# A change to a kernel

A Trainium2 kernel in Tile for eight cores. Each change is traced through the code before it is run; then its result is given, and at the end why.

## The inputs

From the reference program:

~~~python
kernel_name = 'mk_macaron_d1_jaxref_r8_01b902'
~~~

The reference program's inputs, by name, type and shape, before any split over the cores:

~~~text
L0_attn_x: bfloat16 [1, 1024, 256]
L0_attn_ln1_g: bfloat16 [256]
L0_attn_ln1_b: bfloat16 [256]
L0_attn_ln2_g: bfloat16 [256]
L0_attn_ln2_b: bfloat16 [256]
L0_attn_tm_g: bfloat16 [256]
L0_attn_tm_b: bfloat16 [256]
L0_attn_time_decay: bfloat16 [256]
L0_attn_time_first: bfloat16 [256]
L0_attn_Wk: bfloat16 [256, 256]
L0_attn_Wv: bfloat16 [256, 256]
L0_attn_Wr: bfloat16 [256, 256]
L0_attn_Wo: bfloat16 [256, 256]
L0_attn_bo: bfloat16 [256]
L0_attn_cm_g: bfloat16 [256]
L0_attn_cm_b: bfloat16 [256]
L0_attn_Wck: bfloat16 [256, 1024]
L0_attn_Wcv: bfloat16 [1024, 256]
L0_attn_Wcr: bfloat16 [256, 256]
L0_ffn_norm1_w: bfloat16 [256]
L0_ffn_norm2_w: bfloat16 [256]
L0_ffn_wq: bfloat16 [256, 2048]
L0_ffn_wk: bfloat16 [256, 512]
L0_ffn_wv: bfloat16 [256, 512]
L0_ffn_wo: bfloat16 [2048, 256]
L0_ffn_gate_w: bfloat16 [256, 8]
L0_ffn_w1: bfloat16 [8, 256, 512]
L0_ffn_w3: bfloat16 [8, 256, 512]
L0_ffn_w2: bfloat16 [8, 512, 256]
~~~

## The kernel

This version passes the check below.

~~~python
import numpy as np
from concourse import mybir, bass
import concourse.tile as tile
AF = mybir.ActivationFunctionType
OP = mybir.AluOpType
AX = mybir.AxisListType
BF = mybir.dt.bfloat16
F32 = mybir.dt.float32
F32R = mybir.dt.float32r
F16 = mybir.dt.float16
GROUPS = [list(range(8))]
ALL = ("core_a", "core_b", "hbm")
PAIR = ("core_a", "core_b")
def input_shard_spec():
    return {
        "L0_ffn_wq": (None, ALL),
        "L0_ffn_wk": (None, PAIR),
        "L0_ffn_wv": (None, PAIR),
    }
def _rope_tables():
    hd, s, theta = 128, 1024, 1000000.0
    inv = 1.0 / theta ** (np.arange(0, hd, 2, dtype=np.float32) / hd)
    ang = np.arange(s, dtype=np.float32)[None, :] * inv[:, None].astype(np.float32)
    g = float(hd) ** -0.25
    c = np.cos(ang) * g
    sn = np.sin(ang) * g
    return (
        np.concatenate([c, c], 0).astype(np.float32),
        np.concatenate([-sn, sn], 0).astype(np.float32),
    )
def _core_table():
    t = np.zeros((8, 136), np.float32)
    for r in range(8):
        t[r, :128] = 1023 - (128 * r + np.arange(128))
        if r < 7:
            t[r, 128 + r + 1] = 1.0
    return t
def kernel(tc, ins, outs):
    nc = tc.nc
    out = outs[0]
    P = "L0_ffn_"
    A = "L0_attn_"
    from contextlib import ExitStack
    with ExitStack() as es:
        W = es.enter_context(tc.sbuf_pool(name="w", bufs=1))
        T = es.enter_context(tc.sbuf_pool(name="t", bufs=2))
        PS = es.enter_context(tc.psum_pool(name="ps", bufs=2))
        def big(shape, dt=F32):
            return PS.tile(shape, dt, name="big", tag="big", bufs=2)
        def sm(shape, dt=F32, tag="ev"):
            return PS.tile(shape, dt, name=tag, tag=tag, bufs=3 if tag == "ev" else 1)
        junk = W.tile([1, 1], F32, name="junk")
        def table(func, after):
            nc.scalar.activation(junk[:], after, func)
        def warm(lhsT, rhs, n):
            wps = big([128, 512])
            for _ in range(n):
                nc.tensor.matmul(wps[:, :rhs.shape[-1]], lhsT=lhsT, rhs=rhs, start=True, stop=True)
        x8 = W.tile([128, 8, 256], BF, name="x8", tag="tok8")
        x_src = ins[A + "x"][0, :, :].rearrange("(t p) f -> p t f", p=128)
        wk = W.tile([128, 2, 128], BF, name="wk")
        wq = W.tile([128, 2, 256], BF, name="wq")
        wv = W.tile([128, 2, 128], BF, name="wv")
        row1 = W.tile([1, 256], BF, name="row1")
        ct, st = _rope_tables()
        cosT = W.tile([128, 1024], F32, name="cosT")
        sinT = W.tile([128, 1024], F32, name="sinT")
        dct = nc.inline_tensor(ct, name="cos_tab")
        dst_ = nc.inline_tensor(st, name="sin_tab")
        def cols(w):
            return w.rearrange("(k p) c -> p k c", p=128)
        nc.sync.dma_start(out=x8[:, 0:2, :], in_=x_src[:, 0:2, :])
        nc.scalar.dma_start(out=x8[:, 2:4, :], in_=x_src[:, 2:4, :])
        nc.sync.dma_start(out=x8[:, 4:6, :], in_=x_src[:, 4:6, :])
        nc.scalar.dma_start(out=row1[:], in_=ins[P + "norm1_w"][None, :])
        nc.sync.dma_start(out=x8[:, 6:8, :], in_=x_src[:, 6:8, :])
        nc.scalar.dma_start(out=wk[:], in_=cols(ins[P + "wk"]))
        nc.sync.dma_start(out=wq[:], in_=cols(ins[P + "wq"]))
        nc.scalar.dma_start(out=wv[:], in_=cols(ins[P + "wv"]))
        for hf in range(2):
            hs = slice(512 * hf, 512 * hf + 512)
            nc.sync.dma_start(out=cosT[:, hs], in_=dct[:, hs])
            nc.sync.dma_start(out=sinT[:, hs], in_=dst_[:, hs])
        x_in = W.tile([128, 256], BF, name="x_in")
        percore = W.tile([128, 136], F32, name="percore")
        wo = W.tile([128, 16, 256], BF, name="wo")
        gate_b = W.tile([128, 2, 8], BF, name="gate_b")
        w1 = [W.tile([128, 2, 512], BF, name=f"w1_{e}") for e in range(8)]
        w3 = [W.tile([128, 2, 512], BF, name=f"w3_{e}") for e in range(8)]
        w2 = [W.tile([128, 4, 256], BF, name=f"w2_{e}") for e in range(8)]
        SB = {n: W.tile([128, kt, c], BF, name=n) for n, kt, c in (("Wv", 2, 256), ("Wr", 2, 256), ("Wo", 2, 256), ("Wck", 2, 1024), ("Wcv", 8, 256), ("Wcr", 2, 256))}
        Wv, Wr, Wo, Wck, Wcv, Wcr = (SB[n] for n in ("Wv", "Wr", "Wo", "Wck", "Wcv", "Wcr"))
        BC = {n: W.tile([128, 256], BF, name="bc_" + n) for n in ("ln1_g", "ln1_b", "ln2_g", "ln2_b")}
        g1b, b1b, g2b, b2b = (BC[n] for n in ("ln1_g", "ln1_b", "ln2_g", "ln2_b"))
        bo_row = W.tile([1, 256], BF, name="bo_row")
        rows = W.tile([8, 256], BF, name="rows")
        names = [P + "norm1_w", P + "norm2_w", A + "tm_g", A + "tm_b", A + "cm_g", A + "cm_b", A + "time_decay", A + "time_first"]
        def load_expert(e):
            nc.sync.dma_start(out=w1[e][:], in_=cols(ins[P + "w1"][e]))
            nc.sync.dma_start(out=w3[e][:], in_=cols(ins[P + "w3"][e]))
            nc.sync.dma_start(out=w2[e][:], in_=cols(ins[P + "w2"][e]))
        pid = nc.sync.partition_id()
        ctab = nc.inline_tensor(_core_table(), name="core_tab")
        nc.sync.dma_start(out=x_in[:], in_=ins[A + "x"][0, bass.ds(pid * 128, 128), :])
        nc.sync.dma_start(out=wo[:], in_=cols(ins[P + "wo"]))
        load_expert(0)
        nc.sync.dma_start(out=gate_b[:], in_=cols(ins[P + "gate_w"]))
        nc.sync.dma_start(out=percore[:], in_=ctab[bass.ds(pid, 1), :].to_broadcast([128, 136]))
        for i, n in enumerate(names):
            nc.sync.dma_start(out=rows[i:i + 1, :], in_=ins[n][None, :])
        nc.sync.dma_start(out=SB["Wr"][:], in_=cols(ins[A + "Wr"]))
        for e in range(1, 8):
            load_expert(e)
        for n, t in SB.items():
            if n != "Wr":
                nc.sync.dma_start(out=t[:], in_=cols(ins[A + n]))
        for n, t in BC.items():
            nc.sync.dma_start(out=t[:], in_=ins[A + n][None, :].to_broadcast([128, 256]))
        nc.sync.dma_start(out=bo_row[:], in_=ins[A + "bo"][None, :])
        identf = W.tile([128, 128], F32, name="identf")
        nc.gpsimd.memset(identf[:], 0.0)
        nc.gpsimd.affine_select(out=identf[:], in_=identf[:], compare_op=OP.not_equal, fill=1.0, base=0, pattern=[[-1, 128]], channel_multiplier=1)
        identr = W.tile([128, 128], F32R, name="identr")
        nc.gpsimd.tensor_copy(identr[:], identf[:])
        mhalf = W.tile([128, 1], F32, name="mhalf")
        nc.gpsimd.memset(mhalf[:], -0.5)
        mone = W.tile([128, 1], F32, name="mone")
        nc.gpsimd.memset(mone[:], -1.0)
        table(AF.Exp, mhalf[0:1, 0:1])
        maskb = W.tile([128, 128], BF, name="maskb")
        nc.gpsimd.memset(maskb[:], 0.0)
        nc.gpsimd.affine_select(out=maskb[:], in_=maskb[:], compare_op=OP.is_ge, fill=-1e30, base=0, pattern=[[-1, 128]], channel_multiplier=1)
        ident = W.tile([128, 128], F16, name="ident")
        identb = W.tile([128, 128], BF, name="identb")
        nc.gpsimd.tensor_copy(ident[:], identf[:])
        nc.gpsimd.tensor_copy(identb[:], identf[:])
        halfb = W.tile([1, 128], BF, name="halfb")
        nc.gpsimd.memset(halfb[:], 0.5)
        dumb = W.tile([128, 512], F16, name="dumb")
        nc.vector.memset(dumb[:], 0.0)
        vvs = W.tile([128, 8, 130], F16, name="vv")
        nc.gpsimd.memset(vvs[:, :, 128:130], 1.0)
        def two(tag, shape, dt):
            return [W.tile(shape, dt, name=f"{tag}{i}") for i in range(2)]
        warm(dumb[:, 0:128], dumb[:, 0:256], 15)
        def swapped(dst, src, heads, eng):
            d = dst[:].rearrange("p k (h two c) -> p (k h) two c", h=heads, two=2)
            q = src[:].rearrange("p k (h two c) -> p (k h) two c", h=heads, two=2)
            eng(d[:, :, 0, :], q[:, :, 1, :])
            eng(d[:, :, 1, :], q[:, :, 0, :])
        wkf = W.tile([128, 2, 128], F32R, name="wkf")
        wkrf = W.tile([128, 2, 128], F32R, name="wkrf")
        wqf = W.tile([128, 2, 256], F32R, name="wqf")
        wqrf = W.tile([128, 2, 256], F32R, name="wqrf")
        wvf = W.tile([128, 2, 128], F32R, name="wvf")
        nc.scalar.copy(wkf[:], wk[:])
        swapped(wkrf, wk, 1, nc.scalar.copy)
        wqr = W.tile([128, 2, 256], BF, name="wqr")
        wkr = W.tile([128, 2, 128], BF, name="wkr")
        wts = [(wqf, wqrf, wkf, wkrf, wvf), (wq, wqr, wk, wkr, wv)]
        row1f = W.tile([1, 256], F32, name="row1f")
        nc.scalar.copy(row1f[:], row1[:])
        v1ps = sm([128, 2])
        for k in range(2):
            nc.tensor.transpose(v1ps[:, k:k + 1], row1f[:, k * 128:(k + 1) * 128], identf[0:1, 0:1])
        vec1 = W.tile([128, 2], F32, name="vec1")
        nc.vector.tensor_copy(vec1[:], v1ps[:])
        vec = W.tile([128, 2, 8], F32, name="vec")
        N1, N2, TG, TB, CG, CB, TD, TF = range(8)
        gate_f = W.tile([128, 2, 8], F32, name="gate_f")
        omtf = W.tile([128, 2], F32, name="omtf")
        Wra = W.tile([128, 2, 256], F16, name="Wra")
        Wrb = W.tile([128, 2, 256], F16, name="Wrb")
        decT = W.tile([128, 2, 128], F32, name="decT")
        sel = percore[:, 128:136]
        def v(i, k):
            return vec[:, k, i:i + 1]
        def late_setup():
            rows_f = W.tile([8, 256], F32, name="rows_f")
            nc.gpsimd.tensor_copy(rows_f[:], rows[:])
            vps = sm([128, 2, 8])
            for k in range(2):
                nc.tensor.transpose(vps[:, k, :], rows_f[:, k * 128:(k + 1) * 128], identf[0:8, 0:8])
            nc.vector.tensor_copy(vec[:], vps[:])
            for k in range(2):
                nc.scalar.activation(decT[:, k, :], percore[:, 0:128], AF.Exp, scale=v(TD, k))
                nc.gpsimd.tensor_scalar(out=gate_f[:, k, :], in0=gate_b[:, k, :], scalar1=v(N2, k), scalar2=None, op0=OP.mult)
        cos16 = W.tile([128, 1024], F16, name="cos16")
        sin16 = W.tile([128, 1024], F16, name="sin16")
        def later_setup(marker):
            nc.gpsimd.tensor_copy(wqr[0:1, :, 0:1], marker)
            nc.gpsimd.tensor_copy(wkr[0:1, :, 0:1], marker)
            swapped(wqr, wq, 2, nc.gpsimd.tensor_copy)
            swapped(wkr, wk, 1, nc.gpsimd.tensor_copy)
            for t, f in ((cos16, cosT), (sin16, sinT)):
                nc.gpsimd.tensor_copy(t[0:1, 0:2], marker[:, :, 0])
                nc.gpsimd.tensor_copy(t[:], f[:])
            for t in (Wra, Wrb):
                nc.gpsimd.tensor_copy(t[0:1, :, 0:1], marker)
            nc.gpsimd.tensor_scalar(out=omtf[:], in0=vec[:, :, TF], scalar1=-1.0, scalar2=1.0, op0=OP.mult, op1=OP.add)
            for k in range(2):
                nc.gpsimd.tensor_scalar(out=Wra[:, k, :], in0=Wr[:, k, :], scalar1=v(TF, k), scalar2=None, op0=OP.mult)
                nc.gpsimd.tensor_scalar(out=Wrb[:, k, :], in0=Wr[:, k, :], scalar1=omtf[:, k:k + 1], scalar2=None, op0=OP.mult)
        def rpow(dst, src):
            return nc.gpsimd.tensor_tensor(out=dst, in0=src, in1=mhalf[:].to_broadcast(list(src.shape)), op=OP.pow)
        def stats(src):
            s6 = T.tile([128, 6], F32, name="s6")
            nc.vector.bn_stats(s6[:], src)
            mv = T.tile([128, 2], F32, name="mv")
            nc.vector.bn_aggr(mv[:], s6[:])
            return mv
        def rstd(var, mul, add):
            e = T.tile([128, 1], F32, name="rs_e")
            nc.vector.tensor_scalar(out=e[:], in0=var, scalar1=mul, scalar2=add, op0=OP.mult, op1=OP.add)
            r = T.tile([128, 1], F32, name="rs_r", bufs=4)
            rpow(r[:], e[:])
            return r
        def norm_to(dst, src, mv, r):
            nc.vector.tensor_scalar(out=dst, in0=src, scalar1=mv[:, 0:1], scalar2=r[:], op0=OP.subtract, op1=OP.mult)
        IDS = {F32: identf, F32R: identr, F16: ident}
        def transpose2(src, dt):
            res = []
            for k in range(2):
                ps = sm([128, 128], dt, tag=("ev", "sH")[k])
                nc.tensor.transpose(ps[:], src[:, k * 128:(k + 1) * 128], IDS[dt][:])
                res.append(ps)
            return res
        def warm_after(mm, n):
            with tc.issue_after(mm.ins):
                warm(dumb[:, 0:128], dumb[:], n)
        def gather(dst, src):
            with tc.collective(replica_groups=GROUPS, shared_outs=[dst], sems=1) as cc:
                inc = cc.remote_dma_broadcast_einops(dst, src, remote_sem=cc.sems[0], repeat="R p f -> S p R f")
                cc.wait_inc(cc.sems[0], inc, acquire=[dst])
        def alltoall(dst, src):
            with tc.collective(replica_groups=GROUPS, shared_outs=[dst], sems=1) as cc:
                inc = cc.remote_dma_broadcast_einops(dst, src, remote_sem=cc.sems[0], rearrange="R p (S f) -> S p R f")
                cc.wait_inc(cc.sems[0], inc, acquire=[dst])
        norm_done = [None]
        def local_norm(xall):
            xn8s = [W.tile([128, 4, 256], F32R, name=f"xn8_{c}", tag=f"qT{c}") for c in range(2)]
            mv8 = W.tile([128, 8, 2], F32, name="mv8")
            rs, normed, pows = [], [None], []
            for c in range(2):
                cs = slice(4 * c, 4 * c + 4)
                for t in range(4 * c, 4 * c + 4):
                    s6 = T.tile([128, 6], F32, name="s68", bufs=4)
                    nc.vector.bn_stats(s6[:], x8[:, t, :])
                    nc.vector.bn_aggr(mv8[:, t, :], s6[:])
                e = T.tile([128, 4], F32, name="ln_e")
                nc.vector.tensor_scalar(out=e[:], in0=mv8[:, cs, 1], scalar1=1.0 + 1e-5, scalar2=1e-10, op0=OP.mult, op1=OP.add)
                r = T.tile([128, 4], F32, name="ln_r")
                last_pow = rpow(r[:], e[:])
                rs.append(r)
                pows.append(last_pow)
            with tc.issue_after(last_pow.ins):
                nc.gpsimd.tensor_copy(wvf[:], wv[:])
                swapped(wqrf, wq, 2, nc.gpsimd.tensor_copy)
            nc.vector.tensor_copy(wqf[:], wq[:])
            for c in range(2):
                cs = slice(4 * c, 4 * c + 4)
                r = rs[c]
                nb = T.tile([128, 4], F32, name="ln_nb")
                with tc.issue_after(normed[0].ins if c else pows[0].ins):
                    nc.vector.scalar_tensor_tensor(out=nb[:], in0=mv8[:, cs, 0], scalar=-1.0, in1=r[:], op0=OP.mult, op1=OP.mult)
                for i in range(4):
                    t = 4 * c + i
                    if i == 1 or c and i == 3:
                        nc.scalar.activation(xn8s[c][:, i, :], x8[:, t, :], AF.Identity, scale=r[:, i:i + 1], bias=nb[:, i:i + 1])
                    else:
                        normed[0] = nc.vector.tensor_scalar(out=xn8s[c][:, i, :], in0=x8[:, t, :], scalar1=r[:, i:i + 1], scalar2=nb[:, i:i + 1], op0=OP.mult, op1=OP.add)
                pts = [sm([128, 4, 128], F32R) if c else sm([128, 4, 128], F32R, tag=("ev", "sH")[k]) for k in range(2)]
                for i in range(4):
                    for k in range(2):
                        nc.tensor.transpose(pts[k][:, i, :], xn8s[c][:, i, 128 * k:128 * k + 128], identr[:])
                norm_done[0] = nc.vector.tensor_scalar(out=xall[:, cs, 0:128], in0=pts[0][:], scalar1=vec1[:, 0:1], scalar2=None, op0=OP.mult)
                nc.scalar.activation(xall[:, cs, 128:256], pts[1][:], AF.Copy, scale=vec1[:, 1:2])
        def ffn(xs, s):
            XD = F32R if s == 0 else F16
            xall = W.tile([128, 8, 256], XD, name=f"xall{s}", tag="xall")
            if s == 0:
                local_norm(xall)
            else:
                mv = stats(xs)
                r_n = rstd(mv[:, 1:2], 1.0 + 1e-5, 1e-10)
                xn = T.tile([128, 256], XD, name=f"xn{s}", bufs=1)
                norm_to(xn[:], xs, mv, r_n)
                ps = transpose2(xn[:], XD)
                xnT = W.tile([128, 256], XD, name=f"xnT{s}", tag="xnT")
                nc.vector.tensor_scalar(out=xnT[:, 0:128], in0=ps[0][:], scalar1=vec1[:, 0:1], scalar2=None, op0=OP.mult)
                nc.scalar.activation(xnT[:, 128:256], ps[1][:], AF.Copy, scale=vec1[:, 1:2])
                gather(xall[:], xnT[:])
                warm(xnT[:, 0:128], xnT[:], 9)
            h0 = W.tile([128, 256], F32, name=f"h0{s}", tag="h0")
            def residual():
                m = stats(xs) if s == 0 else mv
                norm_to(h0[:], xs, m, rstd(m[:, 1:2], 1.0, 1e-5))
            if s:
                residual()
            wq, wqr, wk, wkr, wv = wts[s]
            xk = [xall[:, :, k * 128:(k + 1) * 128] for k in range(2)]
            kT = W.tile([128, 1024], XD, name=f"kT{s}", tag="kT")
            qT = [W.tile([128, 1024], XD, name=f"qT{s}_{h}", tag=f"qT{h}") for h in range(2)]
            MD = F32 if s == 0 else F16
            cT, sT = (cosT, sinT) if s == 0 else (cos16, sin16)
            def proj(w, wr, dst, c, mode):
                pa, pb = sm([128, 512])[:], big([128, 512])[:]
                for pp, ww in ((pa, w), (pb, wr)):
                    for k in range(2):
                        nc.tensor.matmul(pp, lhsT=ww[k], rhs=xk[k][:, 4 * c:4 * c + 4, :], start=(k == 0), stop=(k == 1))
                cs = slice(512 * c, 512 * c + 512)
                m1 = T.tile([128, 512], MD, name=f"m1{s}", tag="m1")
                m2 = T.tile([128, 512], MD, name=f"m2{s}", tag="m2")
                nc.vector.tensor_mul(m1[:], pa, cT[:, cs])
                if mode == "act":
                    pbs = T.tile([128, 512], MD, name=f"pbs{s}", tag="pbs", bufs=2)
                    nc.scalar.copy(pbs[:], pb)
                    nc.vector.tensor_mul(m2[:], pbs[:], sT[:, cs])
                elif mode in ("pool1", "pool2"):
                    pbs = T.tile([128, 512], MD, name=f"pbs{s}", tag="pbs", bufs=2)
                    nc.scalar.copy(pbs[:], pb)
                    nc.gpsimd.tensor_mul(m2[:], pbs[:], sT[:, cs])
                else:
                    nc.vector.tensor_mul(m2[:], pb, sT[:, cs])
                (nc.vector if mode in ("dve", "act", "pool1") else nc.gpsimd).tensor_add(dst[:, cs], m1[:], m2[:])
            def proj_k(c, mode):
                proj([wk[:, k, :] for k in range(2)], [wkr[:, k, :] for k in range(2)], kT, c, mode)
            def proj_q(h, c, mode):
                hs = slice(128 * h, 128 * h + 128)
                proj([wq[:, k, hs] for k in range(2)], [wqr[:, k, hs] for k in range(2)], qT[h], c, mode)
            def proj_v(c):
                pv = sm([128, 4, 128])
                for j in range(4):
                    for k in range(2):
                        nc.tensor.matmul(pv[:, j, :], lhsT=xk[k][:, 4 * c + j, :], rhs=wv[:, k, :], start=(k == 0), stop=(k == 1))
                nc.scalar.copy(vvs[:, 4 * c:4 * c + 4, 0:128], pv[:])
            osb = [W.tile([128, 8, 128], F16, name=f"osb{s}_{h}", tag=f"osb{h}") for h in range(2)]
            def scores(h, qt):
                nk = qt + 1
                ss = big([128, 1024]) if qt >= 4 else sm([128, 512], tag="sH")
                for c0 in range(0, nk, 4):
                    c1 = min(nk, c0 + 4)
                    last = c1 == nk
                    nc.tensor.matmul(ss[:, c0 * 128:c1 * 128], lhsT=qT[h][:, qt * 128:qt * 128 + 128], rhs=kT[:, c0 * 128:c1 * 128], start=True, stop=not last)
                    if last:
                        nc.tensor.matmul(ss[:, qt * 128:nk * 128], lhsT=identb[:], rhs=maskb[:], start=False, stop=True)
                nm = T.tile([128, 1], F32, name="nm", bufs=4)
                last_max[0] = nc.vector.tensor_reduce(nm[:], ss[:, :nk * 128], axis=AX.X, op=OP.max, negate=True)
                p = T.tile([128, 1024], F16, name="p", bufs=4)
                nc.scalar.activation(p[:, :nk * 128], ss[:, :nk * 128], AF.Exp, bias=nm[:])
                return p
            def flip(h, qt, p):
                nk = qt + 1
                pt = sm([128, 8, 128], F16)
                for j in range(nk):
                    nc.tensor.transpose(pt[:, j, :], p[:, j * 128:j * 128 + 128], ident[:])
                pTs = T.tile([128, 8, 128], F16, name="pTs", bufs=3)
                (nc.scalar.copy if qt in (2, 3, 4) else nc.vector.tensor_copy)(pTs[:, :nk, :], pt[:, :nk, :])
                return pTs
            last_pv = [None]
            last_max = [None]
            def values(h, qt, pTs):
                nk = qt + 1
                po = sm([128, 129])
                for j in range(nk):
                    last_pv[0] = nc.tensor.matmul(po[:], lhsT=pTs[:, j, :], rhs=vvs[:, j, 0:129], start=(j == 0), stop=(j == nk - 1))
                return po
            def collect(po):
                ou = T.tile([128, 129], F32, name="ou", bufs=4)
                nc.scalar.copy(ou[:], po[:])
                return ou
            def normalise(h, qt, ou, eng):
                rd = T.tile([128, 1], F32, name="rd", bufs=4)
                if eng is nc.vector:
                    nc.vector.reciprocal(rd[:], ou[:, 128:129])
                    nc.vector.tensor_scalar(out=osb[h][:, qt, :], in0=ou[:, 0:128], scalar1=rd[:], scalar2=None, op0=OP.mult)
                else:
                    nc.gpsimd.tensor_tensor(out=rd[:], in0=ou[:, 128:129], in1=mone[:], op=OP.pow)
                    nc.gpsimd.tensor_mul(osb[h][:, qt, :], ou[:, 0:128], rd[:].to_broadcast([128, 128]))
            oall = [W.tile([128, 8, 128], F16, name=f"oall{s}_{h}", tag=f"oall{h}") for h in range(2)]
            oaTs = [W.tile([128, 8, 128], F16, name=f"oaT{s}_{h}", tag=f"oaT{h}") for h in range(2)]
            def flip_out(h):
                for g in range(2):
                    pt = sm([128, 4, 128], F16, tag=("ev", "sH")[g])
                    for j in range(4):
                        nc.tensor.transpose(pt[:, j, :], oall[h][:, 4 * g + j, :], ident[:])
                    (nc.vector.tensor_copy if g == 0 else nc.scalar.copy)(oaTs[h][:, 4 * g:4 * g + 4, :], pt[:])
            def add_out(h, dst):
                for r in range(8):
                    nc.tensor.matmul(dst, lhsT=oaTs[h][:, r, :], rhs=wo[:, 2 * r + h, :], start=False, stop=(h == 1 and r == 7))
            units = [(0, qt) for qt in (0, 1, 4, 2, 5, 3, 6)] + [(1, 3), (0, 7)] + [(1, qt) for qt in (2, 7, 1, 6, 0, 5, 4)]
            proj_k(0, "dve" if s == 0 else "act")
            proj_q(0, 0, "pool" if s == 0 else "act")
            proj_v(0)
            proj_k(1, "dve" if s == 0 else "act")
            proj_q(0, 1, "pool1" if s == 0 else "act")
            early = [scores(*units[0]), scores(*units[1])]
            proj_v(1)
            NU = len(units)
            pp_, pT_, po_, ou_ = {}, {}, {}, {}
            E = mybir.EngineType
            for _ in range(1):
                for i in range(-3, NU + 2):
                    if i in (-1, 0):
                        proj_q(1, i + 1, "pool2")
                    if i == 5 and s == 0:
                        late_setup()
                        with tc.issue_after(last_max[0].ins):
                            residual()
                    if 0 <= i - 1 < NU:
                        ou_[i - 1] = collect(po_[i - 1]) if i - 1 < NU - 3 else po_[i - 1]
                    if i + 3 < NU:
                        pp_[i + 3] = early[i + 3] if i < -1 else scores(*units[i + 3])
                    if 0 <= i - 2 < NU:
                        normalise(*units[i - 2], ou_[i - 2], nc.gpsimd if i - 2 < NU - 3 else nc.vector)
                    if 0 <= i + 1 < NU:
                        pT_[i + 1] = flip(*units[i + 1], pp_[i + 1])
                    if 0 <= i < NU:
                        po_[i] = values(*units[i], pT_[i])
                    if i == 10:
                        alltoall(oall[0][:], osb[0][:].rearrange("p a b -> p (a b)"))
            alltoall(oall[1][:], osb[1][:].rearrange("p a b -> p (a b)"))
            table(AF.Silu, osb[1][0:1, 0, 0:1])
            with tc.issue_after(last_pv[0].ins):
                flip_out(0)
                hps = sm([128, 257])
                nc.tensor.matmul(hps[:, 0:256], lhsT=identf[:], rhs=h0[:], start=True, stop=False)
            add_out(0, hps[:, 0:256])
            flip_out(1)
            add_out(1, hps[:, 0:256])
            nc.vector.memset(hps[:, 256:257], (256 * 1e-5) ** 0.5)
            warm(oaTs[1][:, 7, :], dumb[:], 4)
            hh = W.tile([128, 256], F32, name=f"hh{s}", tag="hh")
            sq = T.tile([128, 257], F32, name="sq", bufs=1)
            ms = T.tile([128, 1], F32, name="ms")
            nc.scalar.activation(sq[:], hps[:], AF.Square, scale=1.0 / 16, accum_out=ms[:])
            nc.scalar.copy(hh[:], hps[:, 0:256])
            r2 = T.tile([128, 1], F32, name="r2")
            rpow(r2[:], ms[:])
            pg2 = sm([128, 2, 128])
            for k in range(2):
                nc.tensor.transpose(pg2[:, k, :], hh[:, k * 128:(k + 1) * 128], identf[:])
            hhT = T.tile([128, 2, 128], F32, name="hhT", bufs=1)
            nc.scalar.copy(hhT[:], pg2[:])
            h2 = T.tile([128, 256], F16, name="h2", bufs=1)
            nc.vector.tensor_scalar(out=h2[:], in0=hh[:], scalar1=r2[:], scalar2=None, op0=OP.mult)
            ps = transpose2(h2[:], F16)
            h2b = T.tile([128, 2, 128], F16, name="h2b", bufs=1)
            nc.vector.tensor_scalar(out=h2b[:, 0, :], in0=ps[0][:], scalar1=v(N2, 0), scalar2=None, op0=OP.mult)
            nc.scalar.activation(h2b[:, 1, :], ps[1][:], AF.Copy, scale=v(N2, 1))
            pg = sm([128, 8])
            for k in range(2):
                nc.tensor.matmul(pg[:], lhsT=hhT[:, k, :], rhs=gate_f[:, k, :], start=(k == 0), stop=(k == 1))
            lg = T.tile([128, 8], F32, name="lg")
            nc.vector.tensor_scalar(out=lg[:], in0=pg[:], scalar1=r2[:], scalar2=None, op0=OP.mult)
            m8 = T.tile([128, 8], F32, name="m8")
            nc.vector.max(m8[:], lg[:])
            dd = T.tile([128, 1], F32, name="dd")
            nc.vector.tensor_sub(dd[:], m8[:, 0:1], m8[:, 1:2])
            th = T.tile([128, 1], F32, name="th")
            nc.scalar.activation(th[:], dd[:], AF.Tanh, scale=0.5)
            ga = T.tile([128, 2], F32, name="ga")
            nc.vector.tensor_scalar(out=ga[:, 0:1], in0=th[:], scalar1=-0.25, scalar2=0.25, op0=OP.mult, op1=OP.add)
            nc.vector.tensor_scalar(out=ga[:, 1:2], in0=th[:], scalar1=0.5, scalar2=None, op0=OP.mult)
            wA = T.tile([128, 8], F32, name="wA")
            nc.vector.tensor_scalar(out=wA[:], in0=lg[:], scalar1=m8[:, 1:2], scalar2=ga[:, 0:1], op0=OP.is_ge, op1=OP.mult)
            wB = T.tile([128, 8], F32, name="wB")
            nc.vector.tensor_scalar(out=wB[:], in0=lg[:], scalar1=m8[:, 0:1], scalar2=ga[:, 1:2], op0=OP.is_ge, op1=OP.mult)
            ww = T.tile([128, 8], F32, name="ww")
            nc.vector.tensor_add(ww[:], wA[:], wB[:])
            acc = W.tile([128, 256], F32, name=f"acc{s}", tag="acc")
            nc.vector.scalar_tensor_tensor(out=acc[:], in0=hh[:], scalar=0.5, in1=xs, op0=OP.mult, op1=OP.add)
            res = acc
            def up(e, f0, nf):
                p1 = sm([128, nf, 128], tag=("sH", "ev")[(e + f0 // 2) % 2])
                p3 = sm([128, nf, 128])
                for pp, wx in ((p1, w1[e]), (p3, w3[e])):
                    for f in range(nf):
                        fs = slice((f0 + f) * 128, (f0 + f) * 128 + 128)
                        for k in range(2):
                            nc.tensor.matmul(pp[:, f, :], lhsT=wx[:, k, fs], rhs=h2b[:, k, :], start=(k == 0), stop=(k == 1))
                si = T.tile([128, nf, 128], F16, name="si", tag=f"si{nf}")
                nc.scalar.activation(si[:], p1[:], AF.Silu)
                gg = T.tile([128, nf, 128], F16, name="gg", tag=f"gg{nf}")
                nc.vector.tensor_mul(gg[:], si[:], p3[:])
                return si, gg
            def up_all(e):
                return [(f0, nf, *up(e, f0, nf)) for f0, nf in (((0, 2), (2, 2)) if e == 7 else ((0, 4),))]
            gs = {0: up_all(0)}
            for e in range(8):
                if e < 7:
                    gs[e + 1] = up_all(e + 1)
                if s == 0 and e == 1:
                    later_setup(gs[1][0][3][0:1, 0:2, 0:1])
                py = big([128, 256])
                for f0, nf, _, gg in gs[e]:
                    for f in range(nf):
                        last_w2 = nc.tensor.matmul(py[:], lhsT=gg[:, f, :], rhs=w2[e][:, f0 + f, :], start=(f0 + f == 0), stop=(f0 + f == 3))
                if e == 7 and s == 1:
                    res = W.tile([128, 256], BF, name="fin")
                nc.vector.scalar_tensor_tensor(out=res[:], in0=py[:], scalar=ww[:, e:e + 1], in1=acc[:], op0=OP.mult, op1=OP.add)
            if s == 0:
                table(AF.Exp, gs[7][1][2][0:1, 0, 0:1])
                warm_after(last_w2, 9)
            return res
        def send_halo(dst, src):
            nc.vector.tensor_mul(dst, src[:, None, :].to_broadcast([128, 8, 2]), sel[:, :, None].to_broadcast([128, 8, 2]))
        def recv_sum(dst, src):
            with nc.allow_low_precision("at most one nonzero term"):
                nc.vector.tensor_reduce(dst, src.rearrange("p r c -> p c r"), axis=AX.X, op=OP.add)
        def two_ln(src, g, b, rs_add, name):
            mv = stats(src)
            ra = rstd(mv[:, 1:2], 1.0, rs_add)
            t = T.tile([128, 256], F32, name="tl_t", bufs=1)
            nc.vector.scalar_tensor_tensor(out=t[:], in0=src, scalar=mv[:, 0:1], in1=g, op0=OP.subtract, op1=OP.mult)
            u = T.tile([128, 256], F32, name="tl_u", bufs=1)
            nc.vector.scalar_tensor_tensor(out=u[:], in0=t[:], scalar=ra[:], in1=b, op0=OP.mult, op1=OP.add)
            mv2 = stats(u[:])
            rb = rstd(mv2[:, 1:2], 1.0, 1e-12)
            n = T.tile([128, 256], F16, name="tl_n", bufs=1)
            norm_to(n[:], u[:], mv2, rb)
            return n, mv
        def affine_T(dst, n, gi, bi):
            ps = transpose2(n[:], F16)
            nc.vector.tensor_scalar(out=dst[:, 0, 1:129], in0=ps[0][:], scalar1=v(gi, 0), scalar2=v(bi, 0), op0=OP.mult, op1=OP.add)
            nc.scalar.activation(dst[:, 1, 1:129], ps[1][:], AF.Identity, scale=v(gi, 1), bias=v(bi, 1))
        xa = ffn(x_in[:], 0)
        n2, mv = two_ln(xa[:], g1b[:], b1b[:], 1e-17, "a")
        xlnT = W.tile([128, 2, 130], F16, name="xlnT")
        affine_T(xlnT, n2, TG, TB)
        pay = W.tile([128, 8, 4], F32, name="pay")
        send_halo(pay[:, :, 2:4], xlnT[:, :, 128])
        vm = T.tile([128, 2], F32, name="vm")
        for hh in range(2):
            pvv = sm([128, 128], tag="ev")
            for k in range(2):
                nc.tensor.matmul(pvv[:], lhsT=Wv[:, k, hh * 128:hh * 128 + 128], rhs=xlnT[:, k, 1:129], start=(k == 0), stop=(k == 1))
            sq = T.tile([128, 128], F32, name="sqv")
            nc.vector.tensor_tensor_reduce(out=sq[:], in0=pvv[:], in1=decT[:, hh, :], scale=1.0, scalar=0.0, op0=OP.mult, op1=OP.add, accum_out=vm[:, hh:hh + 1])
        nc.vector.tensor_copy(pay[:, :, 0:2], vm[:, None, :].to_broadcast([128, 8, 2]))
        dpay = W.tile([128, 8, 4], F32, name="dpay")
        alltoall(dpay[:], pay[:].rearrange("p a b -> p (a b)"))
        rz = rstd(mv[:, 1:2], 1.0, 1e-5)
        z = W.tile([128, 256], F32, name="z")
        norm_to(z[:], xa[:], mv, rz)
        pr = sm([128, 256], tag="sH")
        for k in range(2):
            nc.tensor.matmul(pr[:], lhsT=xlnT[:, k, 1:129], rhs=Wra[:, k, :], start=(k == 0), stop=False)
        pc = sm([128, 256])
        nc.tensor.matmul(pc[:], lhsT=halfb[:], rhs=bo_row[:], start=True, stop=False)
        recv_sum(xlnT[:, :, 0], dpay[:, :, 2:4])
        vms = T.tile([128, 2], F32, name="vms")
        recv_sum(vms[:], dpay[:, :, 0:2])
        vmb = W.tile([128, 2, 128], F16, name="vmb")
        nc.vector.tensor_scalar(out=vmb[:], in0=vms[:, :, None].to_broadcast([128, 2, 128]), scalar1=0.5, scalar2=None, op0=OP.mult)
        for k in range(2):
            nc.tensor.matmul(pr[:], lhsT=xlnT[:, k, 0:128], rhs=Wrb[:, k, :], start=False, stop=(k == 1))
        thr = T.tile([128, 256], F32, name="thr", bufs=1)
        nc.scalar.activation(thr[:], pr[:], AF.Tanh, scale=0.5)
        for k in range(2):
            mm = nc.tensor.matmul(pc[:], lhsT=vmb[:, k, :], rhs=Wo[:, k, :], start=False, stop=(k == 1))
        warm_after(mm, 12)
        tm = T.tile([128, 256], F32, name="tm", bufs=1)
        nc.vector.scalar_tensor_tensor(out=tm[:], in0=thr[:], scalar=1.0, in1=pc[:], op0=OP.add, op1=OP.mult)
        x2 = W.tile([128, 256], F32, name="x2")
        nc.vector.tensor_add(x2[:], tm[:], z[:])
        base = W.tile([128, 256], F32, name="base")
        nc.gpsimd.tensor_add(base[:], x2[:], xa[:])
        n4, _ = two_ln(x2[:], g2b[:], b2b[:], 1e-12, "b")
        xcT = W.tile([128, 2, 130], F16, name="xcT")
        affine_T(xcT, n4, CG, CB)
        pay2 = W.tile([128, 8, 2], F16, name="pay2")
        send_halo(pay2[:], xcT[:, :, 128])
        dpay2 = W.tile([128, 8, 2], F16, name="dpay2")
        alltoall(dpay2[:], pay2[:].rearrange("p a b -> p (a b)"))
        kr = W.tile([128, 8, 128], F16, name="kr")
        kc = W.tile([128, 8, 128], F16, name="kc")
        for hf in range(2):
            pk = sm([128, 4, 128], tag=("ev", "sH")[hf])
            for f in range(4):
                for k in range(2):
                    c0 = (4 * hf + f) * 128
                    nc.tensor.matmul(pk[:, f, 1:128], lhsT=Wck[:, k, c0:c0 + 128], rhs=xcT[:, k, 1:128], start=(k == 0), stop=(k == 1))
            fs = slice(4 * hf, 4 * hf + 4)
            nc.scalar.activation(kr[:, fs, 1:128], pk[:, :, 1:128], AF.Relu, scale=1.0 / 16)
            nc.vector.tensor_mul(kc[:, fs, 1:128], kr[:, fs, 1:128], kr[:, fs, 1:128])
        prc = sm([128, 256])
        for k in range(2):
            nc.tensor.matmul(prc[:], lhsT=xcT[:, k, 1:129], rhs=Wcr[:, k, :], start=(k == 0), stop=(k == 1))
        thc = T.tile([128, 256], F32, name="thc", bufs=1)
        nc.scalar.activation(thc[:], prc[:], AF.Tanh, scale=0.5)
        recv_sum(xcT[:, :, 0], dpay2[:])
        pk0 = sm([128, 8, 1])
        for f in range(8):
            for k in range(2):
                nc.tensor.matmul(pk0[:, f, :], lhsT=Wck[:, k, f * 128:f * 128 + 128], rhs=xcT[:, k, 0:1], start=(k == 0), stop=(k == 1))
        kr0 = T.tile([128, 8, 1], F16, name="kr0")
        nc.scalar.activation(kr0[:], pk0[:], AF.Relu, scale=1.0 / 16)
        nc.vector.tensor_mul(kc[:, :, 0:1], kr0[:], kr0[:])
        pvc = sm([128, 256])
        for f in range(8):
            mm = nc.tensor.matmul(pvc[:], lhsT=kc[:, f, :], rhs=Wcv[:, f, :], start=(f == 0), stop=(f == 7))
        warm_after(mm, 6)
        u = T.tile([128, 256], F32, name="u", bufs=1)
        nc.vector.scalar_tensor_tensor(out=u[:], in0=thc[:], scalar=1.0, in1=pvc[:], op0=OP.add, op1=OP.mult)
        xb = W.tile([128, 256], F32, name="xb")
        nc.vector.scalar_tensor_tensor(out=xb[:], in0=u[:], scalar=128.0, in1=base[:], op0=OP.mult, op1=OP.add)
        fin = ffn(xb[:], 1)
        fall = W.tile([128, 8, 256], BF, name="fall", tag="tok8")
        for hf, eng in ((0, nc.sync), (1, nc.scalar)):
            rs = slice(64 * hf, 64 * hf + 64)
            gather(fall[rs], fin[rs])
            eng.dma_start(out=out[0, :, :].rearrange("(r p) f -> p r f", p=128)[rs], in_=fall[rs])
~~~

## The check

Each version is built for the chip and then run in the instruction-level simulator with its race detector on. The run must end, and the outputs must be finite and agree with the reference within bounds. A version can fail by a data race, a semaphore race, a deadlock, NaN or inf, wrong values, a read of memory that it has not written, or a refusal by the build. The simulator fills memory that was never written with NaN and refuses most reads of bytes that still belong to an earlier tile. Tile gives a tile its slot at its first write; tiles of one tag take their slots in the order in which the code first writes them, while other ready work may be reordered; a deadlock over slots is found when the kernel is built.

## Change 1, to the kernel above

~~~diff
--- before.py
+++ after.py
@@ -182,6 +182,7 @@
             for k in range(2):
                 nc.tensor.transpose(vps[:, k, :], rows_f[:, k * 128:(k + 1) * 128], identf[0:8, 0:8])
             nc.vector.tensor_copy(vec[:], vps[:])
+            nc.gpsimd.tensor_scalar(out=vec[:, :, CG:CB + 1], in0=vec[:, :, CG:CB + 1], scalar1=1.0 / 16, scalar2=None, op0=OP.mult)
             for k in range(2):
                 nc.scalar.activation(decT[:, k, :], percore[:, 0:128], AF.Exp, scale=v(TD, k))
                 nc.gpsimd.tensor_scalar(out=gate_f[:, k, :], in0=gate_b[:, k, :], scalar1=v(N2, k), scalar2=None, op0=OP.mult)
@@ -290,7 +291,7 @@
                 nc.vector.tensor_scalar(out=xnT[:, 0:128], in0=ps[0][:], scalar1=vec1[:, 0:1], scalar2=None, op0=OP.mult)
                 nc.scalar.activation(xnT[:, 128:256], ps[1][:], AF.Copy, scale=vec1[:, 1:2])
                 gather(xall[:], xnT[:])
-                warm(xnT[:, 0:128], xnT[:], 9)
+                warm(xnT[:, 0:128], xnT[:], 15)
             h0 = W.tile([128, 256], F32, name=f"h0{s}", tag="h0")
             def residual():
                 m = stats(xs) if s == 0 else mv
@@ -401,8 +402,8 @@
             E = mybir.EngineType
             for _ in range(1):
                 for i in range(-3, NU + 2):
-                    if i in (-1, 0):
-                        proj_q(1, i + 1, "pool2")
+                    if i in (0, 2):
+                        proj_q(1, i // 2, "pool2")
                     if i == 5 and s == 0:
                         late_setup()
                         with tc.issue_after(last_max[0].ins):
@@ -501,7 +502,7 @@
                 nc.vector.scalar_tensor_tensor(out=res[:], in0=py[:], scalar=ww[:, e:e + 1], in1=acc[:], op0=OP.mult, op1=OP.add)
             if s == 0:
                 table(AF.Exp, gs[7][1][2][0:1, 0, 0:1])
-                warm_after(last_w2, 9)
+                warm_after(last_w2, 15)
             return res
         def send_halo(dst, src):
             nc.vector.tensor_mul(dst, src[:, None, :].to_broadcast([128, 8, 2]), sel[:, :, None].to_broadcast([128, 8, 2]))
@@ -545,9 +546,10 @@
         norm_to(z[:], xa[:], mv, rz)
         pr = sm([128, 256], tag="sH")
         for k in range(2):
-            nc.tensor.matmul(pr[:], lhsT=xlnT[:, k, 1:129], rhs=Wra[:, k, :], start=(k == 0), stop=False)
+            mm = nc.tensor.matmul(pr[:], lhsT=xlnT[:, k, 1:129], rhs=Wra[:, k, :], start=(k == 0), stop=False)
         pc = sm([128, 256])
         nc.tensor.matmul(pc[:], lhsT=halfb[:], rhs=bo_row[:], start=True, stop=False)
+        warm_after(mm, 4)
         recv_sum(xlnT[:, :, 0], dpay[:, :, 2:4])
         vms = T.tile([128, 2], F32, name="vms")
         recv_sum(vms[:], dpay[:, :, 0:2])
@@ -559,7 +561,7 @@
         nc.scalar.activation(thr[:], pr[:], AF.Tanh, scale=0.5)
         for k in range(2):
             mm = nc.tensor.matmul(pc[:], lhsT=vmb[:, k, :], rhs=Wo[:, k, :], start=False, stop=(k == 1))
-        warm_after(mm, 12)
+        warm_after(mm, 16)
         tm = T.tile([128, 256], F32, name="tm", bufs=1)
         nc.vector.scalar_tensor_tensor(out=tm[:], in0=thr[:], scalar=1.0, in1=pc[:], op0=OP.add, op1=OP.mult)
         x2 = W.tile([128, 256], F32, name="x2")
@@ -573,8 +575,15 @@
         send_halo(pay2[:], xcT[:, :, 128])
         dpay2 = W.tile([128, 8, 2], F16, name="dpay2")
         alltoall(dpay2[:], pay2[:].rearrange("p a b -> p (a b)"))
-        kr = W.tile([128, 8, 128], F16, name="kr")
         kc = W.tile([128, 8, 128], F16, name="kc")
+        def relu_sq(dst, src):
+            kr = T.tile([128, 8, 128], F16, name="kr")
+            if src.shape[-1] > 1:
+                nc.scalar.activation(kr[:, 0:src.shape[1], 1:128], src, AF.Relu)
+            else:
+                nc.vector.tensor_scalar(out=kr[:, :, 0:1], in0=src, scalar1=0.0, scalar2=None, op0=OP.max)
+            r = kr[:, 0:src.shape[1], 1:128] if src.shape[-1] > 1 else kr[:, :, 0:1]
+            nc.vector.tensor_mul(dst, r, r)
         for hf in range(2):
             pk = sm([128, 4, 128], tag=("ev", "sH")[hf])
             for f in range(4):
@@ -582,32 +591,32 @@
                     c0 = (4 * hf + f) * 128
                     nc.tensor.matmul(pk[:, f, 1:128], lhsT=Wck[:, k, c0:c0 + 128], rhs=xcT[:, k, 1:128], start=(k == 0), stop=(k == 1))
             fs = slice(4 * hf, 4 * hf + 4)
-            nc.scalar.activation(kr[:, fs, 1:128], pk[:, :, 1:128], AF.Relu, scale=1.0 / 16)
-            nc.vector.tensor_mul(kc[:, fs, 1:128], kr[:, fs, 1:128], kr[:, fs, 1:128])
+            relu_sq(kc[:, fs, 1:128], pk[:, :, 1:128])
         prc = sm([128, 256])
         for k in range(2):
             nc.tensor.matmul(prc[:], lhsT=xcT[:, k, 1:129], rhs=Wcr[:, k, :], start=(k == 0), stop=(k == 1))
         thc = T.tile([128, 256], F32, name="thc", bufs=1)
-        nc.scalar.activation(thc[:], prc[:], AF.Tanh, scale=0.5)
+        nc.scalar.activation(thc[:], prc[:], AF.Tanh, scale=8.0)
         recv_sum(xcT[:, :, 0], dpay2[:])
         pk0 = sm([128, 8, 1])
         for f in range(8):
             for k in range(2):
                 nc.tensor.matmul(pk0[:, f, :], lhsT=Wck[:, k, f * 128:f * 128 + 128], rhs=xcT[:, k, 0:1], start=(k == 0), stop=(k == 1))
-        kr0 = T.tile([128, 8, 1], F16, name="kr0")
-        nc.scalar.activation(kr0[:], pk0[:], AF.Relu, scale=1.0 / 16)
-        nc.vector.tensor_mul(kc[:, :, 0:1], kr0[:], kr0[:])
+        relu_sq(kc[:, :, 0:1], pk0[:])
         pvc = sm([128, 256])
         for f in range(8):
             mm = nc.tensor.matmul(pvc[:], lhsT=kc[:, f, :], rhs=Wcv[:, f, :], start=(f == 0), stop=(f == 7))
-        warm_after(mm, 6)
+        warm_after(mm, 10)
         u = T.tile([128, 256], F32, name="u", bufs=1)
         nc.vector.scalar_tensor_tensor(out=u[:], in0=thc[:], scalar=1.0, in1=pvc[:], op0=OP.add, op1=OP.mult)
         xb = W.tile([128, 256], F32, name="xb")
         nc.vector.scalar_tensor_tensor(out=xb[:], in0=u[:], scalar=128.0, in1=base[:], op0=OP.mult, op1=OP.add)
         fin = ffn(xb[:], 1)
         fall = W.tile([128, 8, 256], BF, name="fall", tag="tok8")
-        for hf, eng in ((0, nc.sync), (1, nc.scalar)):
-            rs = slice(64 * hf, 64 * hf + 64)
-            gather(fall[rs], fin[rs])
+        halves = [slice(0, 64), slice(64, 128)]
+        with tc.collective(replica_groups=GROUPS, shared_outs=[fall[:]], sems=2) as cc:
+            incs = [cc.remote_dma_broadcast_einops(fall[rs], fin[rs], remote_sem=cc.sems[i], repeat="R p f -> S p R f") for i, rs in enumerate(halves)]
+            for i, rs in enumerate(halves):
+                cc.wait_inc(cc.sems[i], incs[i], acquire=[fall[rs]])
+        for rs, eng in zip(halves, (nc.sync, nc.scalar)):
             eng.dma_start(out=out[0, :, :].rearrange("(r p) f -> p r f", p=128)[rs], in_=fall[rs])
~~~

### Trace

1. Hunks in order.
- `late_setup`: an in-place GpSimd multiply on `vec[:, :, CG:CB + 1]`, which is [128,2,2] fp32.
- `ffn`, s=1: `warm` goes from 9 to 15 matmuls, tag `big`.
- Unit loop: `proj_q(1, 0)` moves to i=0 and `proj_q(1, 1)` to i=2; tags `ev`, `big`, `m1`, `m2`, `pbs`, buffer `qT[1]`.
- End of `ffn`, s=0: warm count 9 to 15.
- Time mix: `mm` bound to the `Wra` matmul, a new `warm_after(mm, 4)`, and a later count 12 to 16.
- Channel mix: `kr` moves from pool W to pool T, `kr0` goes, `relu_sq` appears, the 1/16 scales go, the tanh scale becomes 8.0, a warm count goes from 6 to 10.
- Output: two collectives of one semaphore become one collective with `sems=2`.

2. The `vec` write. The indices are N1=0, N2=1, TG=2, TB=3, CG=4, CB=5, so `CG:CB + 1` covers exactly cm_g and cm_b for both k. The PSUM copy `nc.vector.tensor_copy(vec[:], vps[:])` writes them first, and Tile orders the GpSimd write behind it by the overlap. The operand is SBUF, so GpSimd may touch it. Is the scale applied twice, since `ffn` runs twice? `if i == 5 and s == 0` admits one call. The other readers of `vec` use TD, N2, TF, TG and TB, outside the slice. Only `affine_T(xcT, n4, CG, CB)` reads the slice, much later, with a tracked dependency.

3. Does the algebra stay whole? Now xcT' = n·g/16 + b/16 = xcT/16.
- Main columns: formerly relu(Wck·xcT / 16), now relu(Wck·xcT'); equal.
- Halo: `send_halo(pay2[:], xcT[:, :, 128])` ships scaled data, so column 0 is scaled too, and `max(pk0, 0)` equals the former Relu with 1/16.
- Receptance: the tanh argument was 0.5·prc; prc' = prc/16, and 8.0/16 = 0.5.
- `base` is built from `x2` and `xa`, not from `xcT`, and `scalar=128.0` is unaffected.
The fp16 change is a power of two, so rounding differs only among tiny subnormal values. No use of `xcT` lacks its compensation.

4. `relu_sq` shapes. First call: `src` is `pk[:, :, 1:128]`, shape [128,4,127]. It writes `kr[:, 0:4, 1:128]` and multiplies those same bytes into `kc[:, 0:4, 1:128]`. Second call: the second slot, into `kc[:, 4:8, 1:128]`. Third call: `pk0[:]` is [128,8,1], so the else branch writes `kr[:, :, 0:1]` and reads the same slice back into `kc[:, :, 0:1]`. Does the third tile, on the slot of the first, read stale bytes? The bytes read are exactly those VectorE has just written, and the slot's former reader was the first multiply on the same queue. The Trainium skill warns that VectorE queue order alone does not make a read-after-write safe; the dependency on the `kr` tile is what Tile turns into a wait. VectorE has one PSUM input here, the permitted number, and the output is SBUF fp16. `kc` is filled in all columns before the `Wcv` matmuls.

5. SBUF space, in bytes per partition with 32-byte padding.
- Pool W before: inputs and tables 15904; `wo` and `gate_b` 8224; experts 49152; `SB`, `BC` and the two rows 15360; constants through `vv` 5248; QKV copies 8704; `row1f` and small vectors 1216; `Wra`, `Wrb`, `decT`, `rows_f` 4096; `cos16`, `sin16` 4096; `xall` to `qT` 22080; `osb`, `oall`, `oaT` 12288; the rest 12672. Sum 159040.
- Pool T before: about 46240 for the large tags and 54 small slots of 32, 1728, hence 47968.
- Total 207008. The change takes 2048 from W, adds 2·2048 to T and removes two `kr0` slots of 32, giving 208992. Against about 208 KiB, about 3,800 remain.

6. The moved projections. Unit 7 is (1,3), the first with h=1; its `scores` is written at i=4, after `proj_q(1, 0)` at i=0. The first h=1 unit needing columns 512 and up is unit 10, (1,7), at i=7, after `proj_q(1, 1)` at i=2. The others follow, so every column of `qT[1]` is written before it is read.

7. Can the slots deadlock? Tag `ev` has three.
- First writes: i=-1 pt0; i=0 pa0, pt1, po0; i=1 pt2, po1; i=2 pa1, pt3, po2.
- pa1 takes the slot after po0's release; `collect(po_[0])` is written at i=1, before it. pt3 needs pt2, copied at i=1. po2 needs po1, collected at i=2 ahead of `values`.
- Tag `big` has two: unit 2 scores (i=-1), pb0 (i=0), unit 4 scores (i=1), pb1 (i=2), unit 6 scores (i=3). Each tile is released by an ACT copy or Exp that precedes the tile two later.
- The m1, m2 and pbs tiles are consumed within their own call.
At the late trip i=10 no projection remains. The GpSimd add at i=2 precedes the `normalise` of unit 0 and waits on nothing from it. No cycle forms.

8. The warm matmuls. `wps` is a `big` tile, with its own banks, written with start=True and read by no one. At the new place `pr` is open in `sH` and `pc` in `ev`, so the `first_mm` clears touch other banks; the Trainium skill states that a clear covers only the output's own bank. The edge runs from an earlier TensorE matmul to later ones, so it points forward. `mm` is rebound by the `Wo` loop before `warm_after(mm, 16)`. `dumb` is zeroed and 512 wide; `xnT` is 256 wide, and 15 repeats change no shape.

9. The output collective. `shared_outs=[fall[:]]` covers both halves. Broadcast i signals `cc.sems[i]`, and `wait_inc(cc.sems[i], incs[i], acquire=[fall[rs]])` waits on that same semaphore. Could one half's arrivals satisfy the other's wait? They use distinct semaphores, one per in-flight transfer. Both sends precede both waits on every core, so no core withholds data a peer needs. Each output DMA reads `fall[rs]` after its acquire. The slot formerly of `x8` is covered by declaring the whole `fall` tile shared. The builder's internals for collectives are not printed; the two-semaphore form is consistent with the `sems` argument and indexed use.

10. Weighing: no step leaves a fault. The riskiest new access is the pair of remote writes into `fall` within one collective, closed by `cc.wait_inc(cc.sems[i], incs[i], acquire=[fall[rs]])`. The next is the scale folded into `vec`, closed by the tanh's `scale=8.0` and the dropped 1/16 factors. The forecast is that the version passes.

Verdict before the run: it passes the check (chance of passing: 87 in 100).

### Result

The version passed the check.

## Why change 1 passed

A near version was refused by the build:

~~~text
AssertionError: scalar_tensor_tensor: in0 and in1 cannot both be in PSUM; an instruction reads at most one non-scalar input from PSUM (copy one to SBUF first)
~~~

From that version to this one:

~~~diff
--- before.py
+++ after.py
@@ -578,5 +578,11 @@
         kc = W.tile([128, 8, 128], F16, name="kc")
         def relu_sq(dst, src):
-            nc.vector.scalar_tensor_tensor(out=dst, in0=src, scalar=0.0, in1=src, op0=OP.max, op1=OP.mult)
+            kr = T.tile([128, 8, 128], F16, name="kr")
+            if src.shape[-1] > 1:
+                nc.scalar.activation(kr[:, 0:src.shape[1], 1:128], src, AF.Relu)
+            else:
+                nc.vector.tensor_scalar(out=kr[:, :, 0:1], in0=src, scalar1=0.0, scalar2=None, op0=OP.max)
+            r = kr[:, 0:src.shape[1], 1:128] if src.shape[-1] > 1 else kr[:, :, 0:1]
+            nc.vector.tensor_mul(dst, r, r)
         for hf in range(2):
             pk = sm([128, 4, 128], tag=("ev", "sH")[hf])
~~~

It holds because no instruction of the new `relu_sq` takes two tensor inputs from PSUM. The near version ran `nc.vector.scalar_tensor_tensor(out=dst, in0=src, scalar=0.0, in1=src, op0=OP.max, op1=OP.mult)`. There `src` is `pk[:, :, 1:128]` or `pk0[:]`, both made by `sm`, hence PSUM. The build refused it: in0 and in1 "cannot both be in PSUM".

The deciding rule, at most one non-scalar PSUM input, comes from the message. The Trainium skill agrees, and adds that the chip reads a second PSUM input as zeros without an error; that outcome is not run here.

In this version the first instruction reads `src` once: ScalarE's `AF.Relu` for the wide case, VectorE's `OP.max` with 0.0 for the single column. Both write `kr`, a `T.tile` in SBUF, and `nc.vector.tensor_mul(dst, r, r)` reads only SBUF.

`r` selects exactly the part just written: `kr[:, 0:4, 1:128]` for each half, `kr[:, :, 0:1]` for the column. So the unwritten remainder of each tile is never read.

The trace in hindsight. The forecast was right. Step 4 decided it: it counted one PSUM input for the VectorE step and matched the bytes written in `kr` with those read. Recounted: 4 × 127 columns for each half and 8 × 1 for the halo column; W 159040 plus T 47968 is 207008, and minus 2048, plus 4096, minus 64 gives 208992, leaving about 3,800 below about 212,800. The `ev` and `big` slot orders of step 7 also recount. 

Step 9 leaned on collective internals that are not printed. In the form used here, `wait_inc` only declares a count and holds no engine; each output DMA waits through its `acquire`. The pass settles, for the simulator, the doubts over the two semaphores, the space and the slots.

To carry over. When a fused VectorE instruction on a matmul result is written or split, check which memory each tensor input lives in: at most one may be PSUM, and a staged SBUF copy must be read only where that same tile has been written.
